# A change to a kernel

A Trainium2 kernel in Tile. Each change is traced through the code before it is run; then its result is given, and at the end why.

## The inputs

The reference program's inputs, by name, type and shape:

~~~text
x: float32 [4, 512, 128, 64]
L0_conv_ln_attn_g: float32 [8192]
L0_conv_ln_attn_b: float32 [8192]
L0_conv_ln_freq_g: float32 [8192]
L0_conv_ln_freq_b: float32 [8192]
L0_conv_ln_time_g: float32 [8192]
L0_conv_ln_time_b: float32 [8192]
L0_conv_Wk: float32 [8192, 64]
L0_conv_Wv: float32 [8192, 64]
L0_conv_Wr: float32 [8192, 64]
L0_conv_Wo: float32 [64, 8192]
L0_conv_w_decay: float32 [64]
L0_conv_freq_W: float32 [64, 64, 3]
L0_conv_freq_b: float32 [64]
L0_conv_time_W: float32 [8192, 1, 3]
L0_conv_time_b: float32 [8192]
L0_conv_time_ln_g: float32 [8192]
L0_conv_time_ln_b: float32 [8192]
L0_conv_ffn_W1: float32 [64, 256]
L0_conv_ffn_b1: float32 [256]
L0_conv_ffn_W2: float32 [256, 64]
L0_conv_ffn_b2: float32 [64]
L1_conv_w_real: float32 [64, 128, 128]
L1_conv_w_imag: float32 [64, 128, 128]
~~~

## The kernel

This version passes the check below.

~~~python
from contextlib import ExitStack
import numpy as np
import concourse.bass as bass
import concourse.tile as tile
from concourse import mybir
from concourse.masks import make_identity
from concourse._compat import with_exitstack
F32 = mybir.dt.float32
AF = mybir.ActivationFunctionType
ALU = mybir.AluOpType
PSUM = bass.MemoryType.PSUM
DRAM = bass.MemoryType.DRAM
P = 128
T = 512
NF = 128
H = 64
D = NF * H
NCH = D // P
SL = 512
NS = D // SL
NPR = NCH // 2
NT = T // P
S = 64
FF = 4 * H
M = 128
KMA = 25
HALO = KMA // 2
MODES = np.concatenate([np.arange(0, M, 2), np.arange(1, M, 2)])
EPS = 1e-5
G1, B1, G2, B2, G3, B3, TB, G4, B4, W0, W1, W2 = range(12)
@with_exitstack
def conv_seq_kernel(
    ctx: ExitStack,
    tc: tile.TileContext,
    x: bass.AP,
    xt: bass.AP,
    vecs: bass.AP,
    wkvr: bass.AP,
    wo: bass.AP,
    wdec: bass.AP,
    wconv: bass.AP,
    fbias: bass.AP,
    w1: bass.AP,
    fb1: bass.AP,
    w2: bass.AP,
    fb2: bass.AP,
    wri: bass.AP,
    dft: bass.AP,
    dfte: bass.AP,
    idft: bass.AP,
    avg: bass.AP,
    avgh: bass.AP,
    out: bass.AP,
):
    B = x.shape[0]
    dram = ctx.enter_context(tc.tile_pool(name="dram", bufs=1, space=DRAM))
    x4 = [dram.tile([T, D], F32, tag=f"x4_{b}", name=f"x4_{b}") for b in range(B)]
    layer0(tc, dram, x, xt, vecs, wkvr, wo, wdec, wconv, fbias, w1, fb1, w2, fb2, x4)
    layer1(tc, x4, wri, dft, dfte, idft, avg, avgh, out)
@with_exitstack
def layer0(ctx, tc, dram, x, xt, vecs, wkvr, wo, wdec, wconv, fbias, w1, fb1, w2, fb2, x4):
    nc = tc.nc
    B = x.shape[0]
    x2d = [dram.tile([NCH, P, T], F32, tag=f"x2_{b}", name=f"x2_{b}") for b in range(B)]
    tod = [dram.tile([NCH, P, T], F32, tag=f"to_{b}", name=f"to_{b}") for b in range(B)]
    cgd = dram.tile([NCH, P], F32, tag="cgd", name="cgd")
    const = ctx.enter_context(tc.tile_pool(name="const", bufs=1))
    fr = ctx.enter_context(tc.tile_pool(name="fr", bufs=3))
    bk = ctx.enter_context(tc.tile_pool(name="bk", bufs=2))
    rowp = ctx.enter_context(tc.tile_pool(name="rowp", bufs=1))
    tiny = ctx.enter_context(tc.tile_pool(name="tiny", bufs=2))
    ps_a = ctx.enter_context(tc.tile_pool(name="ps_a", bufs=1, space=PSUM))
    ps_c = ctx.enter_context(tc.tile_pool(name="ps_c", bufs=1, space=PSUM))
    ps_s = ctx.enter_context(tc.tile_pool(name="ps_s", bufs=1, space=PSUM))
    ps_m = ctx.enter_context(tc.tile_pool(name="ps_m", bufs=1, space=PSUM))
    ps_p = ctx.enter_context(tc.tile_pool(name="ps_p", bufs=1, space=PSUM))
    def two(pool, tag):
        return pool.tile([P, 2, SL], F32, tag=tag, name=tag)
    ident = const.tile([P, P], F32, name="ident")
    make_identity(nc, ident)
    mhalf = const.tile([P, NT], F32, name="mhalf")
    nc.gpsimd.memset(mhalf, -0.5)
    ones = const.tile([P, 32], F32, name="ones")
    nc.gpsimd.memset(ones, 1.0)
    pick = const.tile([P, 2], F32, name="pick")
    nc.gpsimd.memset(pick, 0.0)
    for q in range(4):
        nc.gpsimd.memset(pick[32 * q : 32 * q + 1, q % 2 : q % 2 + 1], 1.0 / D)
    onesd = const.tile([P, 1], F32, name="onesd")
    nc.gpsimd.memset(onesd, 1.0 / D)
    def load(name, src):
        t = const.tile(list(src.shape), F32, name=name)
        nc.scalar.dma_start(t, src)
        return t
    vec = load("vec", vecs)
    wc_sb = load("wc_sb", wconv)
    dec = load("dec", wdec)
    fb_sb = load("fb_sb", fbias)
    w1_sb = load("w1_sb", w1)
    fb1_sb = load("fb1_sb", fb1)
    w2_sb = load("w2_sb", w2)
    fb2_sb = load("fb2_sb", fb2)
    sel = const.tile([P, 2, 2, S], F32, name="sel")
    for k in range(2):
        for i in range(2):
            nc.vector.tensor_copy(sel[:, k, i, :], ident[:, k * S : (k + 1) * S])
    nc.scalar.activation(dec, dec, AF.Exp)
    nc.scalar.activation(dec, dec, AF.Exp, scale=-1.0)
    decb = const.tile([P, T], F32, name="decb")
    nc.vector.tensor_copy(decb, dec.to_broadcast([P, T]))
    cb = const.tile([P, NCH], F32, name="cb")
    cgr = const.tile([P, NCH // 4, P], F32, name="cgr")
    tb_all = const.tile([P, NCH], F32, name="tb_all")
    fix = const.tile([P, NCH, 2], F32, name="fix")
    def prepare():
        cg = tiny.tile([P, NCH], F32, tag="t0", name="cg", bufs=1)
        pc = two(ps_c, "c")
        for k, v in ((0, B2), (1, G2)):
            o = pc[:, k, :]
            nc.tensor.matmul(o[:, 0:NCH], lhsT=wc_sb[:, 0:P], rhs=vec[:, v, :], start=True, stop=True)
            nc.tensor.matmul(
                o[0:H, 1:NCH], lhsT=wc_sb[H:P, P:], rhs=vec[H:P, v, 0 : NCH - 1], start=False, stop=True,
                skip_group_check=True,
            )
            nc.tensor.matmul(
                o[H:P, 0 : NCH - 1], lhsT=wc_sb[0:H, P:], rhs=vec[0:H, v, 1:NCH], start=False, stop=True,
                skip_group_check=True,
            )
        nc.vector.tensor_scalar(cb, pc[:, 0, 0:NCH], fb_sb, None, ALU.add)
        nc.vector.tensor_scalar_mul(cg, pc[:, 1, 0:NCH], -1.0)
        pg = two(ps_c, "c")
        nc.tensor.transpose(pg[0:NCH, 0, 0:P], cg, ident)
        cgt = tiny.tile([NCH, P], F32, tag="cgt", name="cgt", bufs=1)
        nc.vector.tensor_copy(cgt, pg[0:NCH, 0, 0:P])
        nc.scalar.dma_start(cgd, cgt)
        cg4 = cgd.rearrange("(i q) p -> q i p", q=4)
        for q in range(4):
            nc.scalar.dma_start(cgr[32 * q : 32 * q + 1, :, :], cg4[q : q + 1])
        t0 = tiny.tile([P, NCH], F32, tag="t0", name="t0", bufs=1)
        t1 = tiny.tile([P, NCH], F32, tag="t1", name="t1", bufs=1)
        nc.vector.tensor_tensor(t0, vec[:, W0, :], vec[:, B3, :], ALU.mult)
        nc.vector.tensor_tensor(t1, vec[:, W1, :], vec[:, B3, :], ALU.mult)
        nc.vector.tensor_tensor(t1, t1, t0, ALU.add)
        nc.vector.tensor_scalar_mul(fix[:, :, 0], t1, -1.0)
        nc.vector.tensor_scalar_mul(fix[:, :, 1], t0, -1.0)
        nc.vector.tensor_tensor(tb_all, vec[:, W2, :], vec[:, B3, :], ALU.mult)
        nc.vector.tensor_tensor(tb_all, tb_all, t1, ALU.add)
        nc.vector.tensor_tensor(tb_all, tb_all, vec[:, TB, :], ALU.add)
        for k in (W0, W1, W2):
            nc.vector.tensor_tensor(vec[:, k, :], vec[:, k, :], vec[:, G3, :], ALU.mult)
    sums = {}
    def rsqrt(rs, var):
        nc.gpsimd.tensor_scalar(rs, var, EPS, None, ALU.add)
        nc.gpsimd.tensor_tensor(rs, rs, mhalf, ALU.pow)
    def cols(name):
        return tiny.tile([P, NT], F32, tag=name, name=name)
    def spread(ps, col):
        for t in range(NT):
            nc.tensor.matmul(
                ps[:, t * P : (t + 1) * P], lhsT=col[:, t : t + 1].to_broadcast([P, P]), rhs=ident,
                start=True, stop=True,
            )
    def add_up(st, i, pair, squares, first, last):
        for j in range(2):
            for k, src in ((0, pair), (1, squares)):
                q = 2 * j + k
                nc.tensor.matmul(
                    st[32 * q : 32 * q + 32, :], lhsT=ones, rhs=src[:, j, :],
                    start=first, stop=last,
                )
    def finish(st, ps, tag):
        s_sb = rowp.tile([P, SL], F32, tag="s", name="s_sb")
        nc.scalar.copy(s_sb, st)
        pm = ps()
        for t in range(NT):
            nc.tensor.matmul(
                pm[:, 0, 2 * t : 2 * t + 2], lhsT=s_sb[:, t * P : (t + 1) * P], rhs=pick,
                start=True, stop=True,
            )
        me = tiny.tile([P, NT, 2], F32, tag=f"me{tag}", name="me")
        nc.vector.tensor_copy(me.rearrange("p t k -> p (t k)"), pm[:, 0, 0 : 2 * NT])
        return me[:, :, 0], me[:, :, 1]
    def moments(mean, square, tag):
        var, rs, mrs = cols(f"var{tag}"), cols(f"rs{tag}"), cols(f"mrs{tag}")
        nc.vector.tensor_tensor(var, mean, mean, ALU.mult)
        nc.vector.tensor_tensor(var, square, var, ALU.subtract)
        rsqrt(rs, var)
        nc.vector.tensor_tensor(mrs, mean, rs, ALU.mult)
        return rs, mrs
    def rows(ps, a, b, names):
        pb = ps()
        spread(pb[:, 0, :], a)
        spread(pb[:, 1, :], b)
        both = rowp.tile([P, 2, SL], F32, tag=names, name=names)
        nc.scalar.copy(both, pb)
        return both[:, 0, :], both[:, 1, :]
    def pair_of(row):
        return row.unsqueeze(1).to_broadcast([P, 2, SL])
    def load_x(b, i):
        xp = fr.tile([P, 2, SL], F32, tag="xp", name="xp")
        nc.sync.dma_start(xp, xt[b, 2 * i : 2 * i + 2].rearrange("c p t -> p c t"))
        return xp
    def c_bank():
        return two(ps_c, "c")
    attention = {}
    carried = {}
    causal = {}
    free_s = [True]
    def project(b):
        pa = two(ps_m, "m") if b == 1 else two(ps_a, "a")
        if b == 0:
            psum_w = two(ps_m, "m")
            psum_q = ps_p.tile([P, SL], F32, tag="p", name="psum_q")
            st = ps_s.tile([P, SL], F32, tag="s", name="st")
        else:
            stt = rowp.tile([P, NT, NS, 6], F32, tag="stt", name="stt")
        waiting = None
        for i in range(NPR):
            first, last = i == 0, i == NPR - 1
            wq = fr.tile([P, 2, 4 * S + 1], F32, tag="wq", name="wq")
            nc.sync.dma_start(wq[:, :, 0 : 4 * S], wkvr[2 * i : 2 * i + 2].rearrange("c p s -> p c s"))
            xp = load_x(b, i)
            if b == 0:
                nc.gpsimd.memset(wq[:, :, 4 * S :], 1.0)
                for j in range(2):
                    c = 2 * i + j
                    at = dict(start=c == 0, stop=c == NCH - 1)
                    w = wq[:, j, :]
                    nc.tensor.matmul(psum_w[:, 0, 0:2], lhsT=w[:, 0:P], rhs=vec[:, G1 : B1 + 1, c], **at)
                    nc.tensor.matmul(psum_w[0:S, 1, 0:2], lhsT=w[:, P : P + S], rhs=vec[:, G1 : B1 + 1, c], **at)
                    nc.tensor.matmul(psum_q[S:P, 0 : S + 1], lhsT=w[:, P + S : P + 2 * S], rhs=w[:, P + S :], **at)
                sq1 = bk.tile([P, 2, SL], F32, tag="sq", name="sq1", bufs=3)
                nc.scalar.activation(sq1, xp, AF.Square)
                if waiting is not None:
                    add_up(st, *waiting, i == 1, False)
                waiting = i, xp, sq1
            else:
                s, h = i // 2, i % 2 * 2
                xk = fr.tile([P, 2, SL], F32, tag="xk", name="xk", bufs=2)
                nc.sync.dma_start(
                    xk, x[b, h * P : (h + 2) * P, s * SL : (s + 1) * SL].rearrange("(t p) d -> p t d", p=P)
                )
                for t in range(2):
                    nc.vector.bn_stats(stt[:, h + t, s, :], xk[:, t, :])
            for j in range(2):
                w = wq[:, j, 0 : 3 * S]
                nc.vector.tensor_scalar_mul(w, w, vec[:, G1, 2 * i + j : 2 * i + j + 1])
            for j in range(2):
                for k in range(2):
                    nc.tensor.matmul(
                        pa[:, k, :], lhsT=wq[:, j, k * P : (k + 1) * P], rhs=xp[:, j, :],
                        start=first and j == 0, stop=last and j == 1,
                    )
                yield 1.0
        if b == 0:
            add_up(st, *waiting, False, True)
        kvrg = rowp.tile([P, 2, SL], F32, tag="kvrg", name="kvrg")
        nc.scalar.copy(kvrg, pa)
        if b == 0:
            attention[b] = kvrg, st, psum_w, psum_q
        else:
            attention[b] = kvrg, stt
    def attend_and_convolve(b):
        kvrg, *left = attention.pop(b)
        rs, sq = cols("rs1"), cols("sq1")
        mean = cols("mean1")
        var = cols("var1")
        if b == 0:
            st, psum_w, psum_q = left
            m1, s1 = finish(st, c_bank, 1)
            nc.vector.tensor_copy(mean, m1)
            nc.vector.tensor_copy(sq, s1)
            nc.vector.tensor_tensor(var, mean, mean, ALU.mult)
            nc.vector.tensor_tensor(var, sq, var, ALU.subtract)
        else:
            stt, = left
            mv = tiny.tile([P, NT, 2], F32, tag="mv", name="mv")
            for t in range(NT):
                nc.vector.bn_aggr(mv[:, t, :], stt[:, t, :, :])
            nc.vector.tensor_copy(mean, mv[:, :, 0])
            nc.vector.tensor_tensor(sq, mean, mean, ALU.mult)
            nc.vector.tensor_tensor(sq, sq, mv[:, :, 1], ALU.add)
            nc.vector.tensor_copy(var, mv[:, :, 1])
        rsqrt(rs, var)
        if b == 0:
            w_sb = const.tile([P, 2, 2], F32, name="w_sb")
            nc.vector.tensor_copy(w_sb[:, 0, :], psum_w[:, 0, 0:2])
            nc.vector.tensor_copy(w_sb[0:S, 1, :], psum_w[0:S, 1, 0:2])
            pw = two(ps_c, "c")
            for q, (k, n) in enumerate(((0, P), (1, P), (0, S))):
                nc.tensor.matmul(
                    pw[:, 0, 2 * q : 2 * q + 2], lhsT=sel[0:n, k, :, :].rearrange("p i s -> p (i s)"),
                    rhs=w_sb[0:n, q // 2, :], start=True, stop=True,
                )
            gw = sums["gw"] = const.tile([P, 3], F32, name="gw")
            bw = sums["bw"] = const.tile([P, 3], F32, name="bw")
            pw3 = pw[:, 0, 0:6].rearrange("p (q k) -> p q k", k=2)
            nc.vector.tensor_scalar_mul(gw, pw3[:, :, 0], -1.0)
            nc.vector.tensor_copy(bw, pw3[:, :, 1])
            qo = sums["qo"] = const.tile([P, S + 1], F32, name="qo")
            nc.vector.tensor_copy(qo[S:P, 0:S], psum_q[S:P, 0:S])
            nc.vector.tensor_scalar_mul(qo[S:P, S:], psum_q[S:P, S : S + 1], 1.0 / D)
        gw, bw, qo = sums["gw"], sums["bw"], sums["qo"]
        rb, mb = rows(c_bank, rs, mean, "rm")
        yield CHAIN
        pk = two(ps_a, "a")
        for k in range(2):
            nc.tensor.matmul(
                pk[:, k, :], lhsT=sel[:, k, :, :].rearrange("p i s -> p (i s)"), rhs=kvrg[:, 0, :],
                start=True, stop=True,
            )
        kv = fr.tile([P, 2, SL], F32, tag="x1", name="kv")
        for k in range(2):
            nc.vector.scalar_tensor_tensor(kv[:, k, :], mb, gw[:, k : k + 1], pk[:, k, :], ALU.mult, ALU.add)
            nc.vector.tensor_tensor(kv[:, k, :], kv[:, k, :], rb, ALU.mult)
        pr = two(ps_a, "a")
        nc.tensor.matmul(
            pr[:, 0, :], lhsT=sel[0:S, 0, :, :].rearrange("p i s -> p (i s)"), rhs=kvrg[0:S, 1, :],
            start=True, stop=True,
        )
        nc.vector.tensor_scalar(kv[:, 1, :], kv[:, 1, :], bw[:, 1:2], None, ALU.add)
        nc.vector.scalar_tensor_tensor(kv[:, 0, :], kv[:, 0, :], bw[:, 0:1], kv[:, 1, :], ALU.add, ALU.mult)
        yield CHAIN
        state = rowp.tile([P, SL], F32, tag="state", name="state")
        nc.vector.tensor_tensor_scan(state, decb, kv[:, 0, :], 0.0, ALU.mult, ALU.add)
        rg = rowp.tile([P, SL], F32, tag="rg", name="rg")
        nc.vector.scalar_tensor_tensor(rg, mb, gw[:, 2:3], pr[:, 0, :], ALU.mult, ALU.add)
        nc.vector.tensor_tensor(rg, rg, rb, ALU.mult)
        nc.scalar.activation(rg, rg, AF.Sigmoid, bias=bw[:, 2:3])
        rst = rowp.tile([P, SL], F32, tag="rst", name="rst")
        nc.vector.tensor_tensor(rst, rg, state, ALU.mult)
        yield CHAIN
        pq = two(ps_c, "c")
        nc.tensor.matmul(pq[S:P, 0, :], lhsT=qo[S:P, 0:S], rhs=rst[S:P, :], start=True, stop=True)
        hs = rowp.tile([P, SL], F32, tag="rg", name="hs")
        nc.vector.scalar_tensor_tensor(hs[S:P, :], kvrg[S:P, 1, :], 2.0, pq[S:P, 0, :], ALU.mult, ALU.add)
        nc.vector.tensor_tensor(hs[S:P, :], hs[S:P, :], rst[S:P, :], ALU.mult)
        pe = two(ps_a, "a")
        for t in range(NT):
            tt = slice(t * P, (t + 1) * P)
            nc.tensor.matmul(pe[:, 0, t : t + 1], lhsT=rst[S:P, tt], rhs=qo[S:P, S:], start=True, stop=True)
            nc.tensor.matmul(pe[:, 1, t : t + 1], lhsT=hs[S:P, tt], rhs=onesd[S:P, :], start=True, stop=True)
        mean2 = cols("mean2")
        nc.vector.tensor_tensor(mean2, pe[:, 0, 0:NT], mean, ALU.add)
        nc.vector.tensor_tensor(sq, pe[:, 1, 0:NT], sq, ALU.add)
        rs, mrs = moments(mean2, sq, 2)
        rb, mb = rows(c_bank, rs, mrs, "rm")
        yield CHAIN
        st = ps_s.tile([P, SL], F32, tag="s", name="st")
        free_s[0] = False
        x1s, zs, waiting = {}, {}, {}
        def attend(i):
            xp = load_x(b, i)
            wo_sb = fr.tile([P, P], F32, tag="wo", name="wo_sb")
            nc.sync.dma_start(wo_sb, wo[:, i, :])
            at = two(ps_a, "a")
            for j in range(2):
                js = slice(j * S, (j + 1) * S)
                nc.tensor.matmul(at[:, j, :], lhsT=wo_sb[js, :], rhs=rst[js, :], start=True, stop=True)
            x1 = x1s[i] = fr.tile([P, 2, SL], F32, tag="x1", name="x1")
            nc.vector.tensor_tensor(x1, at, xp, ALU.add)
            z = zs[i] = fr.tile([P, 2, SL], F32, tag="z", name="z", bufs=4)
            for j in range(2):
                c = 2 * i + j
                nc.vector.scalar_tensor_tensor(z[:, j, :], x1[:, j, :], vec[:, G2, c : c + 1], rb, ALU.mult, ALU.mult)
        def convolve(i):
            z = zs[i]
            cv = two(ps_m, "m") if b > 0 and i % 2 else c_bank()
            for j in range(2):
                q = (2 * i + j) % 4 * 32
                nc.tensor.matmul(
                    cv[:, j, :], lhsT=cgr[q : q + 1, i // 2, :], rhs=mb[q : q + 1, :], start=True, stop=False
                )
            for j in range(2):
                if 2 * i + j > 0:
                    prev = z[:, 0, :] if j else zs[i - 1][:, 1, :]
                    nc.tensor.matmul(cv[0:H, j, :], lhsT=wc_sb[H:P, P:], rhs=prev[H:P, :], start=False,
                                     stop=False)
                if 2 * i + j < NCH - 1:
                    after = zs[i + 1][:, 0, :] if j else z[:, 1, :]
                    nc.tensor.matmul(cv[H:P, j, :], lhsT=wc_sb[0:H, P:], rhs=after[0:H, :], start=False,
                                     stop=False)
            for j in range(2):
                nc.tensor.matmul(cv[:, j, :], lhsT=wc_sb[:, 0:P], rhs=z[:, j, :], start=False, stop=True)
            for j in range(2):
                c = 2 * i + j
                nc.scalar.activation(cv[:, j, :], cv[:, j, :], AF.Gelu_apprx_tanh, bias=cb[:, c : c + 1])
            x2 = two(bk, "x2")
            nc.vector.tensor_tensor(x2, cv, x1s.pop(i), ALU.add)
            nc.gpsimd.dma_start(x2d[b][2 * i : 2 * i + 2].rearrange("c p t -> p c t"), x2)
            sq2 = bk.tile([P, 2, SL], F32, tag="sq", name="sq2", bufs=3)
            nc.scalar.activation(sq2, x2, AF.Square)
            zs.pop(i - 1, None)
            waiting[i] = x2, sq2
        for i in range(NPR + 3):
            if i > 2:
                add_up(st, i - 3, *waiting.pop(i - 3), i == 3, i == NPR + 2)
            if 1 < i < NPR + 2:
                convolve(i - 2)
                yield 5.0
            if i < NPR:
                attend(i)
            yield 2.0
        mean3, sq3 = finish(st, lambda: two(ps_a, "a"), 3)
        free_s[0] = True
        carried[b] = rows(c_bank, *moments(mean3, sq3, 3), "rm3")
    def fetch(tag, src, b, i):
        t = bk.tile([P, 2, SL + 2], F32, tag=tag, name=tag, bufs=3 if tag == "kx" else 2)[:, :, 0:SL]
        nc.sync.dma_start(t, src[b][2 * i : 2 * i + 2].rearrange("c p t -> p c t"))
        return t
    def convolve_time(b):
        rb, mb = carried.pop(b)
        st = two(ps_a, "a")[:, 0, :] if b == B - 1 else ps_p.tile([P, SL], F32, tag="p", name="st4")
        waiting = {}
        for i in range(NPR + 2):
            if i > 1:
                add_up(st, i - 2, *waiting.pop(i - 2), i == 2, i == NPR + 1)
            if i < NPR:
                x2 = fetch("kx", x2d, b, i)
                xr = two(bk, "kd")
                nc.vector.tensor_tensor(xr, x2, pair_of(rb), ALU.mult)
                xh = bk.tile([P, 2, SL + 2], F32, tag="kh", name="xh")
                nc.gpsimd.memset(xh[:, :, 0:2], 0.0)
                nc.vector.tensor_tensor(xh[:, :, 2:], xr, pair_of(mb), ALU.subtract)
                to = bk.tile([P, 2, SL], F32, tag="k3", name="to", bufs=3)
                for j in range(2):
                    c = slice(2 * i + j, 2 * i + j + 1)
                    nc.scalar.activation(
                        to[:, j, :], xh[:, j, 2:], AF.Identity, bias=tb_all[:, c], scale=vec[:, W2, c]
                    )
                    for k, w in ((1, W1), (0, W0)):
                        nc.vector.scalar_tensor_tensor(
                            to[:, j, :], xh[:, j, k : SL + k], vec[:, w, c], to[:, j, :], ALU.mult, ALU.add
                        )
                cc = slice(2 * i, 2 * i + 2)
                nc.vector.tensor_tensor(to[:, :, 0:2], to[:, :, 0:2], fix[:, cc, :], ALU.add)
                nc.gpsimd.dma_start(tod[b][cc].rearrange("c p t -> p c t"), to)
                sq = bk.tile([P, 2, SL], F32, tag="sq4", name="sq4", bufs=2)
                nc.scalar.activation(sq, to, AF.Square)
                waiting[i] = to, sq
            yield 1.0
        mean, sq = finish(st, c_bank, 4)
        rs, mrs = moments(mean, sq, 4)
        causal[b] = rows(c_bank, rs, mrs, "rm" if b == B - 1 else "rm4")
    def feed_forward(b):
        rb, mb = causal.pop(b)
        def residual(i):
            x2 = fetch("kx", x2d, b, i)
            to = fetch("kh", tod, b, i)
            d = two(bk, "kd")
            nc.vector.tensor_tensor(d, to, pair_of(rb), ALU.mult)
            nc.vector.tensor_tensor(d, d, pair_of(mb), ALU.subtract)
            x3 = bk.tile([P, 2, SL], F32, tag="k3", name="x3", bufs=3)
            for j in range(2):
                c = slice(2 * i + j, 2 * i + j + 1)
                nc.scalar.activation(d[:, j, :], d[:, j, :], AF.Identity, bias=vec[:, B4, c], scale=vec[:, G4, c])
            nc.vector.tensor_tensor(x3, d, x2, ALU.add)
            return x3
        x3s = {0: residual(0)}
        mids, x4s, obs = {}, {}, {}
        def widen(c, m):
            x3 = x3s[c // 2][:, c % 2, :]
            pm = c_bank() if m else two(ps_m, "m")
            for h in range(2):
                hs = slice(h * H, (h + 1) * H)
                nc.tensor.matmul(
                    pm[:, h, :], lhsT=w1_sb[hs, m * P : (m + 1) * P], rhs=x3[hs, :], start=True, stop=True
                )
            mid = mids[c, m] = bk.tile([P, 2, SL], F32, tag="mid", name="mid", bufs=4)
            nc.scalar.activation(mid, pm, AF.Gelu_apprx_tanh, bias=fb1_sb[:, m : m + 1])
        def narrow(c):
            pa = ps_p.tile([P, SL], F32, tag="p", name="pa")
            for m in range(2):
                mid = mids.pop((c, m))
                for h in range(2):
                    nc.tensor.matmul(
                        pa[h * H : (h + 1) * H, :], lhsT=w2_sb[:, m, :], rhs=mid[:, h, :],
                        start=(m == 0), stop=(m == 1),
                    )
            x4t = x4s[c] = bk.tile([P, SL], F32, tag="x4t", name="x4t", bufs=3)
            nc.vector.scalar_tensor_tensor(x4t, pa, fb2_sb, x3s[c // 2][:, c % 2, :], ALU.add, ALU.add)
            if c % 2:
                x3s.pop(c // 2)
        def store(c):
            x4t = x4s.pop(c)
            pool, tag = (ps_s, "s") if free_s[0] else (ps_p, "p")
            pt = pool.tile([P, NT, P], F32, tag=tag, name="pt")
            for t in range(NT):
                nc.tensor.transpose(pt[:, t, :], x4t[:, t * P : (t + 1) * P], ident)
            s = c // 4
            if c % 4 == 0:
                obs[s] = bk.tile([P, NT, SL], F32, tag="ob", name="ob")
            nc.scalar.copy(obs[s][:, :, c % 4 * P : (c % 4 + 1) * P], pt)
            if c % 4 == 3:
                nc.gpsimd.dma_start(
                    x4[b][:, s * SL : (s + 1) * SL].rearrange("(t p) d -> p t d", p=P), obs.pop(s)
                )
        for c in range(NCH + 2):
            if c < NCH:
                widen(c, 0)
                widen(c, 1)
            if c % 2 == 0 and c // 2 + 1 < NPR:
                x3s[c // 2 + 1] = residual(c // 2 + 1)
            yield 2.0
            if 0 < c <= NCH:
                narrow(c - 1)
            if c > 1:
                store(c - 2)
            yield 2.5
    CHAIN = 2.0
    def run(stage, b):
        for weight in stage(b):
            yield weight / whole[stage]
    def in_turn(*pairs):
        at, running = [0.0, 0.0], [None, None]
        def step(k):
            n = int(at[k])
            stage, b = pairs[n][k]
            if running[k] is None:
                if stage in needed and b not in needed[stage]:
                    return False
                running[k] = run(stage, b)
            share = next(running[k], None)
            if share is None:
                running[k] = None
                at[k] = n + 1.0
            else:
                at[k] = min(at[k] + share, n + 0.999)
            return True
        while min(at) < len(pairs):
            n = int(min(at))
            k = 1 if at[1] < at[0] + pairs[n][2] else 0
            if at[k] >= len(pairs) or not step(k):
                step(1 - k)
    def nothing(b):
        yield 1.0
    J, A, C, F = project, attend_and_convolve, convolve_time, feed_forward
    needed = {A: attention, C: carried, F: causal}
    whole = {J: 2.0 * NPR, A: 4 * CHAIN + 7.0 * NPR + 6.0, C: NPR + 2.0, F: 4.5 * (NCH + 2), nothing: 1.0}
    with tc.manual_schedule(engines={nc.tensor.engine}):
        for _ in project(0):
            pass
        prepare()
        in_turn(
            ((A, 0), (J, 1), -0.08),
            ((A, 1), (C, 0), 0.06),
            ((J, 2), (F, 0), 0.06),
            ((A, 2), (C, 1), 0.06),
            ((J, 3), (F, 1), 0.06),
            ((A, 3), (C, 2), 0.06),
            ((C, 3), (F, 2), -0.08),
            ((nothing, 3), (F, 3), 0.0),
        )
@with_exitstack
def layer1(ctx, tc, x4, wri, dft, dfte, idft, avg, avgh, out):
    nc = tc.nc
    B = len(x4)
    CG = 4
    G = 2
    const = ctx.enter_context(tc.tile_pool(name="const1", bufs=1))
    spec = ctx.enter_context(tc.tile_pool(name="spec", bufs=1))
    io = ctx.enter_context(tc.tile_pool(name="io", bufs=2))
    ps = ctx.enter_context(tc.tile_pool(name="ps", bufs=4, space=PSUM))
    def load(name, src):
        t = const.tile(list(src.shape), F32, name=name)
        nc.scalar.dma_start(t, src)
        return t
    dft_sb = load("dft_sb", dft)
    dfte_sb = load("dfte_sb", dfte)
    idft_sb = load("idft_sb", idft)
    avg_sb = load("avg_sb", avg)
    avgh_sb = load("avgh_sb", avgh)
    def bank(tag):
        return ps.tile([P, SL], F32, tag=tag, name=tag)
    def by_c(row):
        return row.rearrange("p (a c l) -> p a l c", c=H, l=2)
    def by_n(row):
        return row.rearrange("p (a l c) -> p a l c", c=H, l=2)
    def evacuate(i, dst, src):
        if i % 2:
            nc.scalar.copy(dst, src)
        else:
            nc.vector.tensor_copy(dst, src)
    def slab(b, s):
        xin = io.tile([P, NT, SL], F32, tag="xin", name="xin", bufs=3)
        nc.sync.dma_start(
            xin, x4[b][:, s * SL : (s + 1) * SL].rearrange("(c p) d -> p c d", p=P)
        )
        return xin
    def transform(b, xf):
        for s in range(NS):
            c = slice(s * SL, (s + 1) * SL)
            xin = slab(b, s)
            edge = io.tile([H, SL], F32, tag="edge", name="edge")
            for r in range(2):
                nc.gpsimd.dma_start(edge[32 * r : 32 * r + HALO, :], x4[b][0:HALO, c])
                nc.gpsimd.dma_start(edge[32 * r + HALO : 32 * r + 2 * HALO, :], x4[b][T - HALO : T, c])
            uv = []
            for op in (ALU.add, ALU.subtract):
                t = io.tile([P, 2, SL], F32, tag=f"uv{len(uv)}", name="uv")
                nc.vector.tensor_tensor(t, xin[:, 0:2, :], xin[:, 2:4, :], op)
                uv.append(t)
            pf = [bank("a"), bank("a")]
            for r in range(2):
                at = slice(32 * r, 32 * r + 2 * HALO)
                for h in range(2):
                    hs = slice(h * H, (h + 1) * H)
                    nc.tensor.matmul(pf[r][hs, :], lhsT=dfte_sb[at, hs], rhs=edge[at, :], start=True, stop=False)
            for r in range(2):
                for i in range(2):
                    for h in range(2):
                        nc.tensor.matmul(
                            pf[r][h * H : (h + 1) * H, :], lhsT=dft_sb[:, h, i, r, :], rhs=uv[h][:, i, :],
                            start=False, stop=(i == 1),
                        )
            for r in range(2):
                nc.scalar.copy(by_c(xf[:, r, c]), by_n(pf[r]))
    def mix(xf):
        xc = xf.rearrange("p b r (a c l) -> p b r a c l", c=H, l=2)
        for g in range(H // CG):
            w = io.tile([P, CG, 3, M], F32, tag="w", name="w")
            nc.sync.dma_start(w[:, :, 0:2, :], wri[:, g * CG : (g + 1) * CG, :, :])
            nc.gpsimd.tensor_scalar(w[:, :, 2, :], w[:, :, 1, :], -1.0, 0.0, ALU.mult, ALU.add)
            for q in range(CG // 2):
                c0 = g * CG + 2 * q
                py = [bank("b"), bank("b")]
                for r in range(2):
                    for j in range(2):
                        o = py[r][:, j * G * NF : (j + 1) * G * NF]
                        nc.tensor.matmul(
                            o, lhsT=w[:, 2 * q + j, r, :], rhs=xc[:, :, 0, :, c0 + j, :], start=True,
                            stop=False,
                        )
                        nc.tensor.matmul(
                            o, lhsT=w[:, 2 * q + j, 2 if r == 0 else 0, :], rhs=xc[:, :, 1, :, c0 + j, :],
                            start=False, stop=True,
                        )
                for r in range(2):
                    for b in range(G):
                        evacuate(
                            b,
                            xc[:, b, r, :, c0 : c0 + 2, :],
                            py[r].rearrange("p (c b a l) -> p b a c l", c=2, b=G, l=2)[:, b],
                        )
    def invert(b, xf):
        halves = {}
        def waves(s):
            c = slice(s * SL, (s + 1) * SL)
            out = []
            for i in range(2):
                eo = [bank("a"), bank("a")]
                for r in range(2):
                    for h in range(2):
                        hs = slice(h * H, (h + 1) * H)
                        nc.tensor.matmul(
                            eo[h], lhsT=idft_sb[hs, r, i, :], rhs=xf[hs, r, c],
                            start=(r == 0), stop=(r == 1),
                        )
                even = io.tile([P, SL], F32, tag="even", name="even")
                nc.scalar.copy(even, eo[0])
                pm = io.tile([P, 2, SL], F32, tag=f"uv{i}", name="pm")
                for k, op in enumerate((ALU.add, ALU.subtract)):
                    nc.vector.tensor_tensor(pm[:, k, :], even, eo[1], op)
                out.append(pm)
            halves[s] = out
        def trends(s):
            c = slice(s * SL, (s + 1) * SL)
            xin = slab(b, s)
            halo = io.tile([P, SL], F32, tag="halo", name="halo")
            for j in range(NT):
                at = 32 * j
                if j > 0:
                    nc.sync.dma_start(halo[at : at + HALO, :], x4[b][j * P - HALO : j * P, c])
                    at += HALO
                if j + 1 < NT:
                    nc.sync.dma_start(halo[at : at + HALO, :], x4[b][(j + 1) * P : (j + 1) * P + HALO, c])
            po = [bank("b") for _ in range(NT)]
            for j in range(NT):
                nc.tensor.matmul(po[j], lhsT=avg_sb[:, j, :], rhs=xin[:, j, :], start=True, stop=False)
            for j in range(NT):
                at = slice(32 * j, 32 * j + (HALO if j in (0, NT - 1) else 2 * HALO))
                nc.tensor.matmul(po[j], lhsT=avgh_sb[at, :], rhs=halo[at, :], start=False, stop=True)
            pm = halves.pop(s)
            for j in range(NT):
                nc.vector.tensor_tensor(by_n(xin[:, j, :]), by_n(po[j]), by_c(pm[j % 2][:, j // 2, :]), ALU.add)
            nc.scalar.dma_start(out[b, :, c].rearrange("(c p) d -> p c d", p=P), xin)
        for s in range(NS + 1):
            if s < NS:
                waves(s)
            if s > 0:
                trends(s - 1)
    with tc.manual_schedule(engines={nc.tensor.engine}):
        for b0 in range(0, B, G):
            xf = spec.tile([P, G, 2, D], F32, tag="xf", name="xf")
            for b in range(G):
                transform(b0 + b, xf[:, b, :, :])
            mix(xf)
            for b in range(G):
                invert(b0 + b, xf[:, b, :, :])
def _constants():
    a = np.zeros((T, T))
    for t in range(T):
        for s in range(t - HALO, t + KMA - HALO):
            a[t, min(max(s, 0), T - 1)] += 1.0 / KMA
    around = np.zeros((T, T))
    for t in range(T):
        for s in range(t - HALO, t + KMA - HALO):
            around[t, s % T] += 1.0 / KMA
    k, n = MODES, np.arange(T)
    angle = 2.0 * np.pi * ((k[:, None] * n[None, :]) % T) / T
    waves = np.stack([np.cos(angle), -np.sin(angle)])
    dft = waves @ (np.eye(T) - around)
    dft = np.stack([dft[:, :H, : T // 2], dft[:, H:, : T // 2]])
    at = np.concatenate([np.arange(HALO), np.arange(T - HALO, T)])
    edge = (waves @ (around - a))[:, :, at]
    dfte = np.zeros((2, 32, M))
    dfte[:, : 2 * HALO] = edge.transpose(0, 2, 1)
    weight = np.where(k == 0, 1.0, 2.0)[:, None] / T
    idft = waves * weight
    idft[1, k == 0] = 0.0
    tiles = [slice(i * P, (i + 1) * P) for i in range(NT)]
    avg = np.stack([a[s, s].T for s in tiles], axis=1)
    avgh = np.zeros((NT, 32, P))
    for j, s in enumerate(tiles):
        at = [t for t in range(s.start - HALO, s.start) if t >= 0]
        at += [t for t in range(s.stop, s.stop + HALO) if t < T]
        avgh[j, : len(at)] = a[s][:, at].T
    c = {
        "dft": dft.transpose(3, 0, 1, 2).reshape(2, P, 2, 2, H).transpose(1, 2, 0, 3, 4),
        "dfte": dfte.reshape(2 * 32, M),
        "idft": idft[:, :, : T // 2].reshape(2, M, 2, P).transpose(1, 0, 2, 3),
        "avg": avg,
        "avgh": avgh.reshape(P, P),
    }
    return {n: v.astype(np.float32) for n, v in c.items()}
def _inputs(x, i):
    def cols(v):
        return v.reshape(NCH, P).T
    time_w = i["time_W"].reshape(D, 3)
    vecs = [i[n] for n in ("ln_attn_g", "ln_attn_b", "ln_freq_g", "ln_freq_b", "ln_time_g")]
    vecs += [i[n] for n in ("ln_time_b", "time_b", "time_ln_g", "time_ln_b")]
    vecs += [time_w[:, k] for k in range(3)]
    wkvr = np.concatenate([i["Wk"], i["Wv"], i["Wr"], i["Wo"].T], axis=1)
    wo = i["Wo"].reshape(S, NPR, 2, P).transpose(2, 0, 1, 3)
    taps = i["freq_W"].transpose(2, 1, 0)
    wconv = np.zeros((P, 3 * H), np.float32)
    for a in range(2):
        for b in range(2):
            wconv[a * H : (a + 1) * H, b * H : (b + 1) * H] = taps[a - b + 1]
    wconv[H:, 2 * H :] = taps[0]
    wconv[:H, 2 * H :] = taps[2]
    b = x.shape[0]
    a = {
        "x": x.reshape(b, T, D),
        "xt": x.reshape(b, T, D).transpose(0, 2, 1).reshape(b, NCH, P, T),
        "vecs": np.stack([cols(v) for v in vecs], axis=1),
        "wkvr": wkvr.reshape(NCH, P, 4 * S),
        "wo": wo.reshape(P, NPR, P),
        "wdec": np.concatenate([i["w_decay"]] * 2)[:, None],
        "wconv": wconv,
        "fbias": np.concatenate([i["freq_b"]] * 2)[:, None],
        "w1": np.concatenate([i["ffn_W1"]] * 2, axis=0),
        "fb1": i["ffn_b1"].reshape(2, P).T,
        "w2": i["ffn_W2"].reshape(2, P, H).transpose(1, 0, 2),
        "fb2": np.concatenate([i["ffn_b2"]] * 2)[:, None],
        "wri": np.stack([i["w_real"], i["w_imag"]], axis=2)[:, MODES][..., MODES].transpose(1, 0, 2, 3),
        **_constants(),
    }
    return {n: np.ascontiguousarray(v) for n, v in a.items()}
def kernel(**inputs):
    import concourse.bacc as _bacc
    from concourse.bass_utils import run_bass_kernel_spmd as _run
    given = {n.split("_conv_", 1)[-1]: np.asarray(v) for n, v in inputs.items()}
    x = given.pop("x")
    arrays = _inputs(x, given)
    nc = _bacc.Bacc("TRN2", target_bir_lowering=False, num_devices=1)
    args = [nc.dram_tensor(f"in_{n}", v.shape, F32, kind="ExternalInput").ap() for n, v in arrays.items()]
    args.append(nc.dram_tensor("out_0", (x.shape[0], T, D), F32, kind="ExternalOutput").ap())
    with tile.TileContext(nc) as tc:
        conv_seq_kernel(tc, *args)
    r = _run(nc, [{f"in_{n}": v for n, v in arrays.items()}], core_ids=[0])
    return r.results[0]["out_0"].reshape(x.shape)
~~~

## The check

Each version is built for the chip and then run in the instruction-level simulator with its race detector on. The run must end, and the outputs must be finite and agree with the reference within bounds. A version can fail by a data race, a semaphore race, a deadlock, NaN or inf, wrong values, a read of memory that it has not written, or a refusal by the build. The simulator fills memory that was never written with NaN and refuses most reads of bytes that still belong to an earlier tile. Tile gives a tile its slot at its first write; tiles of one tag take their slots in the order in which the code first writes them, while other ready work may be reordered; a deadlock over slots is found when the kernel is built.

## Change 1, to the kernel above

~~~diff
--- before.py
+++ after.py
@@ -168,10 +168,11 @@
                     st[32 * q : 32 * q + 32, :], lhsT=ones, rhs=src[:, j, :],
                     start=first, stop=last,
                 )
-    def finish(st, ps, tag):
+    def finish(st, tag):
         s_sb = rowp.tile([P, SL], F32, tag="s", name="s_sb")
         nc.scalar.copy(s_sb, st)
-        pm = ps()
+        yield CHAIN
+        pm = c_bank()
         for t in range(NT):
             nc.tensor.matmul(
                 pm[:, 0, 2 * t : 2 * t + 2], lhsT=s_sb[:, t * P : (t + 1) * P], rhs=pick,
@@ -202,9 +203,11 @@
         return xp
     def c_bank():
         return two(ps_c, "c")
-    attention = {}
+    projected = {}
+    scanned = {}
     carried = {}
     causal = {}
+    ready = [0]
     free_s = [True]
     def project(b):
         pa = two(ps_m, "m") if b == 1 else two(ps_a, "a")
@@ -229,7 +232,7 @@
                     nc.tensor.matmul(psum_w[:, 0, 0:2], lhsT=w[:, 0:P], rhs=vec[:, G1 : B1 + 1, c], **at)
                     nc.tensor.matmul(psum_w[0:S, 1, 0:2], lhsT=w[:, P : P + S], rhs=vec[:, G1 : B1 + 1, c], **at)
                     nc.tensor.matmul(psum_q[S:P, 0 : S + 1], lhsT=w[:, P + S : P + 2 * S], rhs=w[:, P + S :], **at)
-                sq1 = bk.tile([P, 2, SL], F32, tag="sq", name="sq1", bufs=3)
+                sq1 = bk.tile([P, 2, SL], F32, tag="sq", name="sq1")
                 nc.scalar.activation(sq1, xp, AF.Square)
                 if waiting is not None:
                     add_up(st, *waiting, i == 1, False)
@@ -257,17 +260,17 @@
         kvrg = rowp.tile([P, 2, SL], F32, tag="kvrg", name="kvrg")
         nc.scalar.copy(kvrg, pa)
         if b == 0:
-            attention[b] = kvrg, st, psum_w, psum_q
+            projected[b] = kvrg, st, psum_w, psum_q
         else:
-            attention[b] = kvrg, stt
-    def attend_and_convolve(b):
-        kvrg, *left = attention.pop(b)
+            projected[b] = kvrg, stt
+    def scan(b):
+        kvrg, *left = projected.pop(b)
         rs, sq = cols("rs1"), cols("sq1")
         mean = cols("mean1")
         var = cols("var1")
         if b == 0:
             st, psum_w, psum_q = left
-            m1, s1 = finish(st, c_bank, 1)
+            m1, s1 = yield from finish(st, 1)
             nc.vector.tensor_copy(mean, m1)
             nc.vector.tensor_copy(sq, s1)
             nc.vector.tensor_tensor(var, mean, mean, ALU.mult)
@@ -301,7 +304,7 @@
             nc.vector.tensor_copy(qo[S:P, 0:S], psum_q[S:P, 0:S])
             nc.vector.tensor_scalar_mul(qo[S:P, S:], psum_q[S:P, S : S + 1], 1.0 / D)
         gw, bw, qo = sums["gw"], sums["bw"], sums["qo"]
-        rb, mb = rows(c_bank, rs, mean, "rm")
+        rb, mb = rows(c_bank, rs, mean, "rm3")
         yield CHAIN
         pk = two(ps_a, "a")
         for k in range(2):
@@ -320,14 +323,14 @@
         )
         nc.vector.tensor_scalar(kv[:, 1, :], kv[:, 1, :], bw[:, 1:2], None, ALU.add)
         nc.vector.scalar_tensor_tensor(kv[:, 0, :], kv[:, 0, :], bw[:, 0:1], kv[:, 1, :], ALU.add, ALU.mult)
+        rg = rowp.tile([P, SL], F32, tag="rg", name="rg")
+        nc.vector.scalar_tensor_tensor(rg, mb, gw[:, 2:3], pr[:, 0, :], ALU.mult, ALU.add)
         yield CHAIN
         state = rowp.tile([P, SL], F32, tag="state", name="state")
         nc.vector.tensor_tensor_scan(state, decb, kv[:, 0, :], 0.0, ALU.mult, ALU.add)
-        rg = rowp.tile([P, SL], F32, tag="rg", name="rg")
-        nc.vector.scalar_tensor_tensor(rg, mb, gw[:, 2:3], pr[:, 0, :], ALU.mult, ALU.add)
         nc.vector.tensor_tensor(rg, rg, rb, ALU.mult)
         nc.scalar.activation(rg, rg, AF.Sigmoid, bias=bw[:, 2:3])
-        rst = rowp.tile([P, SL], F32, tag="rst", name="rst")
+        rst = rowp.tile([P, SL], F32, tag="rst", name="rst", bufs=2)
         nc.vector.tensor_tensor(rst, rg, state, ALU.mult)
         yield CHAIN
         pq = two(ps_c, "c")
@@ -344,8 +347,11 @@
         nc.vector.tensor_tensor(mean2, pe[:, 0, 0:NT], mean, ALU.add)
         nc.vector.tensor_tensor(sq, pe[:, 1, 0:NT], sq, ALU.add)
         rs, mrs = moments(mean2, sq, 2)
+        scanned[b] = rst, rs, mrs
+        yield CHAIN
+    def attend_and_convolve(b):
+        rst, rs, mrs = scanned.pop(b)
         rb, mb = rows(c_bank, rs, mrs, "rm")
-        yield CHAIN
         st = ps_s.tile([P, SL], F32, tag="s", name="st")
         free_s[0] = False
         x1s, zs, waiting = {}, {}, {}
@@ -388,28 +394,30 @@
             x2 = two(bk, "x2")
             nc.vector.tensor_tensor(x2, cv, x1s.pop(i), ALU.add)
             nc.gpsimd.dma_start(x2d[b][2 * i : 2 * i + 2].rearrange("c p t -> p c t"), x2)
-            sq2 = bk.tile([P, 2, SL], F32, tag="sq", name="sq2", bufs=3)
+            sq2 = bk.tile([P, 2, SL], F32, tag="sq", name="sq2")
             nc.scalar.activation(sq2, x2, AF.Square)
             zs.pop(i - 1, None)
             waiting[i] = x2, sq2
         for i in range(NPR + 3):
-            if i > 2:
-                add_up(st, i - 3, *waiting.pop(i - 3), i == 3, i == NPR + 2)
+            if i < NPR:
+                attend(i)
+                yield 1.0
             if 1 < i < NPR + 2:
                 convolve(i - 2)
                 yield 5.0
-            if i < NPR:
-                attend(i)
-            yield 2.0
-        mean3, sq3 = finish(st, lambda: two(ps_a, "a"), 3)
+            if i > 2:
+                add_up(st, i - 3, *waiting.pop(i - 3), i == 3, i == NPR + 2)
+                yield 1.0
+        ready[0] = b + 1
+        mean3, sq3 = yield from finish(st, 3)
         free_s[0] = True
-        carried[b] = rows(c_bank, *moments(mean3, sq3, 3), "rm3")
+        carried[b] = moments(mean3, sq3, 3)
     def fetch(tag, src, b, i):
         t = bk.tile([P, 2, SL + 2], F32, tag=tag, name=tag, bufs=3 if tag == "kx" else 2)[:, :, 0:SL]
         nc.sync.dma_start(t, src[b][2 * i : 2 * i + 2].rearrange("c p t -> p c t"))
         return t
     def convolve_time(b):
-        rb, mb = carried.pop(b)
+        rb, mb = rows(c_bank, *carried.pop(b), "rm3")
         st = two(ps_a, "a")[:, 0, :] if b == B - 1 else ps_p.tile([P, SL], F32, tag="p", name="st4")
         waiting = {}
         for i in range(NPR + 2):
@@ -433,17 +441,16 @@
                             to[:, j, :], xh[:, j, k : SL + k], vec[:, w, c], to[:, j, :], ALU.mult, ALU.add
                         )
                 cc = slice(2 * i, 2 * i + 2)
-                nc.vector.tensor_tensor(to[:, :, 0:2], to[:, :, 0:2], fix[:, cc, :], ALU.add)
+                nc.gpsimd.tensor_tensor(to[:, :, 0:2], to[:, :, 0:2], fix[:, cc, :], ALU.add)
                 nc.gpsimd.dma_start(tod[b][cc].rearrange("c p t -> p c t"), to)
                 sq = bk.tile([P, 2, SL], F32, tag="sq4", name="sq4", bufs=2)
                 nc.scalar.activation(sq, to, AF.Square)
                 waiting[i] = to, sq
             yield 1.0
-        mean, sq = finish(st, c_bank, 4)
-        rs, mrs = moments(mean, sq, 4)
-        causal[b] = rows(c_bank, rs, mrs, "rm" if b == B - 1 else "rm4")
+        mean, sq = yield from finish(st, 4)
+        causal[b] = moments(mean, sq, 4)
     def feed_forward(b):
-        rb, mb = causal.pop(b)
+        rb, mb = rows(c_bank, *causal.pop(b), "rm4")
         def residual(i):
             x2 = fetch("kx", x2d, b, i)
             to = fetch("kh", tod, b, i)
@@ -507,49 +514,51 @@
             if c > 1:
                 store(c - 2)
             yield 2.5
-    CHAIN = 2.0
-    def run(stage, b):
-        for weight in stage(b):
-            yield weight / whole[stage]
+    CHAIN = 6.0
+    LEAD = 0.12
+    def run(b, *stages):
+        for stage in stages:
+            for weight in stage(b):
+                yield weight
     def in_turn(*pairs):
         at, running = [0.0, 0.0], [None, None]
         def step(k):
             n = int(at[k])
-            stage, b = pairs[n][k]
+            b, whole, *stages = pairs[n][k]
             if running[k] is None:
-                if stage in needed and b not in needed[stage]:
+                first = stages[0]
+                if first in needed and b not in needed[first] or first is A and ready[0] < b:
                     return False
-                running[k] = run(stage, b)
-            share = next(running[k], None)
-            if share is None:
+                running[k] = run(b, *stages)
+            weight = next(running[k], None)
+            if weight is None:
                 running[k] = None
                 at[k] = n + 1.0
             else:
-                at[k] = min(at[k] + share, n + 0.999)
+                at[k] = min(at[k] + weight / whole, n + 0.999)
             return True
         while min(at) < len(pairs):
-            n = int(min(at))
-            k = 1 if at[1] < at[0] + pairs[n][2] else 0
+            k = 1 if at[1] < at[0] + LEAD else 0
             if at[k] >= len(pairs) or not step(k):
                 step(1 - k)
     def nothing(b):
         yield 1.0
-    J, A, C, F = project, attend_and_convolve, convolve_time, feed_forward
-    needed = {A: attention, C: carried, F: causal}
-    whole = {J: 2.0 * NPR, A: 4 * CHAIN + 7.0 * NPR + 6.0, C: NPR + 2.0, F: 4.5 * (NCH + 2), nothing: 1.0}
+    J, Z, A, C, F = project, scan, attend_and_convolve, convolve_time, feed_forward
+    needed = {A: scanned, C: carried, F: causal}
+    j, z, a, c, f = 2.0 * NPR, 4 * CHAIN, 7.0 * NPR + CHAIN, NPR + 2.0 + CHAIN, 4.5 * (NCH + 2)
     with tc.manual_schedule(engines={nc.tensor.engine}):
         for _ in project(0):
             pass
         prepare()
         in_turn(
-            ((A, 0), (J, 1), -0.08),
-            ((A, 1), (C, 0), 0.06),
-            ((J, 2), (F, 0), 0.06),
-            ((A, 2), (C, 1), 0.06),
-            ((J, 3), (F, 1), 0.06),
-            ((A, 3), (C, 2), 0.06),
-            ((C, 3), (F, 2), -0.08),
-            ((nothing, 3), (F, 3), 0.0),
+            ((0, z + CHAIN + a, Z, A), (1, j + z, J, Z)),
+            ((0, c, C), (1, a, A)),
+            ((0, f, F), (2, j + z, J, Z)),
+            ((1, c, C), (2, a, A)),
+            ((1, f, F), (3, j + z, J, Z)),
+            ((2, c, C), (3, a, A)),
+            ((2, f, F), (3, c, C)),
+            ((3, f, F), (3, 1.0, nothing)),
         )
 @with_exitstack
 def layer1(ctx, tc, x4, wri, dft, dfte, idft, avg, avgh, out):
~~~

### Trace

1. The diff in order.
   - `finish` loses its `ps` argument, becomes a generator, yields CHAIN between the copy into `s_sb` (rowp, tag "s", one slot) and the `pick` matmuls, and always takes bank tag "c".
   - `sq1` and `sq2` drop from 3 slots to 2.
   - `attend_and_convolve` is split. `scan` keeps the front part, moves its rows to "rm3", computes `rg` earlier and gives `rst` 2 slots.
   - The attend loop runs attend, convolve, add_up, each with a yield. `ready[0]` is set before the last `finish`.
   - `carried` and `causal` hold [P, NT] columns, and `rows` moves into the consumers.
   - The `fix` add moves to gpsimd.
   - `in_turn` takes chains of stages, one LEAD of 0.12 and CHAIN of 6.0. The pairs are rewritten.

2. Numbers: D = 8192, NCH = 64, NPR = 32. So j = 64, z = 24, a = 224 + 6 = 230, c = 34 + 6 = 40, f = 297. Pair 0 has 260 on stream 0 and 88 on stream 1.

3. Are two "sq" slots enough? In the attend loop, `convolve(i-2)` writes sq2(i-2), which needs the slot of sq2(i-4). `add_up(i-4)` was emitted in trip i-1, ahead of `convolve(i-2)` on TensorE. At i = 2 both slots are free; at i = 33 sq2(31) needs sq2(29), added in trip 32. In `project(0)`, sq1(i) needs sq1(i-2), added in trip i-1. `x2` follows the same pattern. Enough.

4. Do "x1" (3 slots) and "z" (4) survive attend coming first? x1(i) needs x1(i-3), read by `convolve(i-3)` in trip i-1. z(i) needs z(i-4), last read as `prev` by `convolve(i-3)`. Both close.

5. `kv` of `scan(1)` also takes "x1" while stage A of batch 0 runs. Its segment starts once at[1] = 70/88 = 0.7955 and at[0] > 0.6755, so past weight 175.6 of 260. After 30 for the scan, trip 21 ends at loop weight 141, attend(22) gives 142 and convolve(20) gives 147. So kv comes just after convolve(20), with x1(21) and x1(22) live, and takes the third slot. x1(23) can then wait for convolve(21), whose matmuls need z(22) but not x1(23). No cycle here. `pr` is now read by `rg` within the segment, so bank "a" is free again before the next attend.

6. The lead of 0.12 makes stream 1 emit the start of `project(1)` before `scan(0)`. Its `pa` takes bank tag "m", still held by psum_w. The reads that free it are the `w_sb` copies on VectorE, traced later but dependent only on matmuls already issued in `project(0)`. Only TensorE is held to manual order, so the copies can run and `pa` proceeds.

7. Operands: gpsimd adds `to` and `fix`, both in SBUF, so the PSUM ban in the Trainium skill's PSUM page does not apply. Space falls: "sq" gives back 4096 bytes per partition, `rst` adds 2048. `scanned`, `carried` and `causal` hold tags with two slots each, one batch pending at a time. `needed` and `ready[0]` keep A(b+1) out until the batch-b loop has been emitted, so "rm" and the "s" bank pass on in order.

8. Can two `finish` calls overlap across the new yield? Each writes `s_sb = rowp.tile([P, SL], F32, tag="s", ...)` with rowp bufs=1, and reads it in matmuls emitted only after `yield CHAIN`. The slot is released by those matmuls, and TensorE stays in emission order. Pair 1 is `((0, c, C), (1, a, A))`, so both streams end with `finish`.

9. The end of pair 1 by hand.
   - C(0) has yielded 34 times at 1/40: at[0] = 1.85, so stream 1 is chosen while at[1] < 1.97.
   - A(1) weights: trips 0 and 1 give 2, trip 2 gives 6, trips 3 to 31 give 203, total 211. Trip 32 gives 217, trip 33 gives 223, trip 34 gives 224.
   - 223/230 puts at[1] at 1.9696, under 1.97, so it steps once more: 224/230 gives 1.9739.
   - Stream 0 steps: C(0) enters `finish`, emits the copy into s_sb (call it X) and yields 6, so at[0] = 1.999.
   - The threshold is now 2.119, so stream 1 steps: A(1) sets `ready[0] = 2`, emits the copy into its own s_sb (Y) and yields; at[1] = 1.999.
   - Stream 1 steps again, as 1.999 < 2.119: A(1) emits its four `pick` matmuls, which read Y, and its moments. Then at[1] = 2.0 and `project(2)` begins, still before stream 0 returns.
   - Only after stream 1 reaches 2.119 does stream 0 emit the `pick` matmuls that read X.

10. Does anything free the slot between X and Y? Y's first write needs X released. X is released by matmuls that sit on TensorE behind the matmuls reading Y. Those cannot issue until Y is written. ScalarE reordering cannot put Y first, because tiles of a tag are first written in code order: X, then Y. X and Y come from different PSUM tiles (st4 in ps_p, st in ps_s), but share one SBUF slot. The cycle stands: copy Y, pick on X, pick on Y, copy Y.

11. Was pair 0 already caught? A(0) copies its s_sb after the loop; `scan(1)` has no `finish` because b = 1 uses bn_stats, and A(1) reaches its own far later than A(0)'s matmuls. `scan(0)` has its own, read before A(0) starts. So pair 1 is the first meeting, and pairs 3 and 5 repeat the same weights.

12. Weighing: the "sq", "x1", "z", "m" and "rm3" rotations hold, and no illegal operand or unwritten read appears. The single "s" slot in rowp is held across a yield by two interleaved `finish` generators whose TensorE readers are emitted in the opposite order to the writers. The interleave is fixed by the weights, so the cycle is there on every schedule. The forecast is a slot deadlock found at build.

Verdict before the run: it deadlocks (chance of passing: 4 in 100).

### Result

The version deadlocked.

~~~text
DeadlockException: Deadlock detected!
Tile wq_4398 (needed by I-4399, InstDMACopy from kernel.py::224) is waiting for a slot of tag 'wq' (without tag= or offset=, a tile's tag is its name) of pool 'fr' (bufs=3); all of that tag's slots are held by wq_4356, wq_4370, wq_4384.
Tile wo_sb_6720 (needed by I-6721, InstDMACopy from kernel.py::361) is waiting for a slot of tag 'wo' of pool 'fr' (bufs=3); all of that tag's slots are held by wo_sb_6611, wo_sb_6623, wo_sb_6649.
Tile xp_4400 (needed by I-4401, InstDMACopy from kernel.py::202) is waiting for a slot of tag 'xp' (without tag= or offset=, a tile's tag is its name) of pool 'fr' (bufs=3); all of that tag's slots are held by xp_4358, xp_4372, xp_4386.
Tile kx_4611 (needed by I-4612, InstDMACopy from kernel.py::417) is waiting for a slot of tag 'kx' (without tag= or offset=, a tile's tag is its name) of pool 'bk' (bufs=3); all of that tag's slots are held by kx_4464, kx_4485, kx_4539.
Tile kh_4541 (needed by I-4542, InstDMACopy from kernel.py::417) is waiting for a slot of tag 'kh' (without tag= or offset=, a tile's tag is its name) of pool 'bk' (bufs=2); all of that tag's slots are held by kh_4466, kh_4487.
Tile s_sb_4337 (needed by I-4338, InstTensorCopy from kernel.py::173) is waiting for a slot of tag 's' of pool 'rowp' (bufs=1); all of that tag's slots are held by s_sb_4335.
If the tiles on a line above must be live at the same time, raise bufs= for their tag or give some of them another tag.
  line 788, in kernel: with tile.TileContext(nc) as tc:
~~~

## Trying a fix

Step 10 already names this cycle. In the message, s_sb_4337 is Y, waiting at line 173 for the one slot of rowp tag 's', and s_sb_4335 is X, which holds it. The stalled wq, xp, wo, kx and kh tiles follow. Two pending copies require two slots.

~~~diff
--- before.py
+++ after.py
@@ -170,5 +170,5 @@
                 )
     def finish(st, tag):
-        s_sb = rowp.tile([P, SL], F32, tag="s", name="s_sb")
+        s_sb = rowp.tile([P, SL], F32, tag="s", name="s_sb", bufs=2)
         nc.scalar.copy(s_sb, st)
         yield CHAIN
~~~

Each of the two streams holds at most one unfinished finish, so two slots let Y be copied while X waits for its later pick matmuls. The slot costs 2048 bytes per partition. With rst adding 2048 and sq giving back 4096, the total equals that of the passing kernel. The remaining risk is a hidden rotation, chiefly k3 with three slots in pair 6, where convolve_time(3) meets feed_forward(2); their steps leave at most two earlier tiles unreleased. Chance of passing: 88 in 100.

The patched version passed the check.

The run confirms that the second `s_sb` slot removes the deadlock and that the rest of the change fits and passes; the patched version was not run on a chip. It cures the fault, adds no order and gives up no part of the change. "Two pending copies require two slots" holds for this emission order only. The passing run covers the three `k3` slots too, in this interleave. The single `rm3` slot still depends on the weights.

## Why change 1 failed

A tile's slot passes on only after its last reader. Here that reader sits on TensorE, which `manual_schedule` keeps in emission order, so a single slot across a yield is safe only if the streams emit their readers in the order of their writes. This comes from the code and the rule on first writes in the check. In the passing kernel, `finish` emitted the copy and the `pick` matmuls with no yield between them.

On a chip. The build stops while the instructions are being ordered, so no program exists and nothing reaches a chip.

The trace in hindsight. The forecast was right, and for the right cause; steps 8 to 10 decided it. The recount gives 211, 217, 223 and 224 of 230 for A(1), 1.97 as the threshold, and 1.999 for both streams. The patched version keeps the lines behind the "sq", "x1" and "m" rotations of steps 3 to 6 and passes, so none of them deadlocks in this interleave. No run tested them one at a time.

To carry over. When a yield is put between the write of a single-slot tile and its readers on a manually ordered engine, run the interleaving weights by hand to the point where two generators both stand at that yield. Check that the readers are emitted in the same order as the writes; otherwise emit the readers in the order of the writes, or give the tile one slot for each generator that can wait there.
